# Respacing the first phase's visits that generate the per-sample adapter weights

A Trainium2 kernel in Tile, reviewed for correctness before it was run.

## The reference

~~~python
import numpy as np
import jax
import jax.numpy as jnp
def _softmax(x, axis=-1):
    return jax.nn.softmax(x, axis=axis)
def _gelu(x):
    return jax.nn.gelu(x, approximate=True)
def _silu(x):
    return jax.nn.silu(x)
def _sigmoid(x):
    return jax.nn.sigmoid(x)
def _layernorm(x, axis=-1, eps=1e-05):
    m = jnp.mean(x, axis=axis, keepdims=True)
    v = jnp.var(x, axis=axis, keepdims=True)
    return (x - m) / jnp.sqrt(v + eps)
def _scatter_add(tgt, idx, src, axis=0):
    return tgt.at[idx].add(src)
def _segment_sum(src, seg, n):
    return jax.ops.segment_sum(src, seg, n)
kernel_name = 'mk_cond_seq_d4_seqx_r4_36b2bd'
def setup_inputs(seed: int=0):
    np.random.seed(seed)
    _w = jnp.asarray
    def _rec_inputs():
        import jax
        import jax.numpy as jnp
        _rk = jax.random.key(seed)
        x = -0.0003929 + 0.9999 * jax.random.normal(jax.random.fold_in(_rk, 1), (64, 64, 256), jnp.float32)
        _lenS = 64 - jax.random.randint(jax.random.fold_in(_rk, 7), (64,), 0, max(1, 64 // 4) + 1, jnp.int32)
        _lenS2 = 64 - jax.random.randint(jax.random.fold_in(_rk, 8), (64,), 0, max(1, 64 // 4) + 1, jnp.int32)
        cond_256 = -0.0209273 + 1.04763 * jax.random.normal(jax.random.fold_in(_rk, 11), (64, 64), jnp.float32)
        return (x, cond_256)
    x, cond_256 = _rec_inputs()
    def _L0_cond_setup():
        import jax, jax.numpy as jnp
        import numpy as np
        EPS = 1e-06
        def act_quant(x):
            scale = 127.0 / jnp.clip(jnp.max(jnp.abs(x), axis=-1, keepdims=True), 1e-05, None)
            return jnp.clip(jnp.round(x * scale), -128.0, 127.0) / scale
        def weight_quant(w):
            scale = 1.0 / jnp.clip(jnp.mean(jnp.abs(w)), 1e-05, None)
            return jnp.clip(jnp.round(w * scale), -1.0, 1.0) / scale
        key = jax.random.key(seed)
        k0, k1, k2, k3, k4 = jax.random.split(key, 5)
        B, S, D, FF, C = (4, 1024, 256, 1024, 64)
        return {'x': jax.random.normal(k0, (B, S, D), jnp.float32), 'cond': jax.random.normal(k1, (B, C), jnp.float32), 'norm_w': jax.random.normal(k2, (D, C), jnp.float32) * 0.02, 'up_w': jax.random.normal(k3, (2 * FF, D), jnp.float32) * 0.02, 'down_w': jax.random.normal(k4, (D, FF), jnp.float32) * 0.02}
    _L0_cond_all = _L0_cond_setup()
    _L0_cond_in = {k: v for k, v in _L0_cond_all.items() if k in ('norm_w', 'up_w', 'down_w')}
    del _L0_cond_all
    def _L1_cond_setup():
        import jax, jax.numpy as jnp
        import numpy as np
        from math import sqrt
        D_MODEL = 256
        N_HEADS = 16
        D_T = 64
        D_HID = 4 * D_MODEL
        EPS = 1e-06
        def _rmsnorm(x):
            return x * jax.lax.rsqrt(jnp.mean(x * x, axis=-1, keepdims=True) + EPS)
        def _ada_rmsnorm(x, t, gamma_w, beta_w):
            gamma = (t @ gamma_w.T)[:, None, :]
            beta = (t @ beta_w.T)[:, None, :]
            return gamma * _rmsnorm(x) + beta
        def _attention(x, W_q, W_k, W_v, W_o):
            b, l, dm = x.shape
            d_head = dm // N_HEADS
            scale = sqrt(N_HEADS / dm)
            def split(y):
                return y.reshape(b, l, N_HEADS, d_head).transpose(0, 2, 1, 3)
            q = split(x @ W_q.T)
            k = split(x @ W_k.T)
            v = split(x @ W_v.T)
            attn = jax.nn.softmax(scale * jnp.einsum('bnqd,bnkd->bnqk', q, k), axis=-1)
            o = jnp.einsum('bnqk,bnkd->bnqd', attn, v)
            o = o.transpose(0, 2, 1, 3).reshape(b, l, dm)
            return o @ W_o.T
        def _swiglu(x, gate_w, hidden_w, out_w, out_b):
            return jax.nn.silu(x @ gate_w.T) * (x @ hidden_w.T) @ out_w.T + out_b
        key = jax.random.key(seed)
        ks = jax.random.split(key, 16)
        s = 0.02
        inp = {'x': jax.random.normal(ks[0], (4, 512, D_MODEL), dtype=jnp.float32), 't': jax.random.normal(ks[1], (4, D_T), dtype=jnp.float32), 'attn_gamma_w': jax.random.normal(ks[2], (D_MODEL, D_T), dtype=jnp.float32) * s, 'attn_beta_w': jax.random.normal(ks[3], (D_MODEL, D_T), dtype=jnp.float32) * s, 'W_q': jax.random.normal(ks[4], (D_MODEL, D_MODEL), dtype=jnp.float32) * s, 'W_k': jax.random.normal(ks[5], (D_MODEL, D_MODEL), dtype=jnp.float32) * s, 'W_v': jax.random.normal(ks[6], (D_MODEL, D_MODEL), dtype=jnp.float32) * s, 'W_o': jax.random.normal(ks[7], (D_MODEL, D_MODEL), dtype=jnp.float32) * s, 'attn_alpha_w': jax.random.normal(ks[8], (D_MODEL, D_T), dtype=jnp.float32) * s, 'ffn_gamma_w': jax.random.normal(ks[9], (D_MODEL, D_T), dtype=jnp.float32) * s, 'ffn_beta_w': jax.random.normal(ks[10], (D_MODEL, D_T), dtype=jnp.float32) * s, 'gate_w': jax.random.normal(ks[11], (D_HID, D_MODEL), dtype=jnp.float32) * s, 'hidden_w': jax.random.normal(ks[12], (D_HID, D_MODEL), dtype=jnp.float32) * s, 'out_w': jax.random.normal(ks[13], (D_MODEL, D_HID), dtype=jnp.float32) * s, 'out_b': jnp.zeros((D_MODEL,), dtype=jnp.float32), 'ffn_alpha_w': jax.random.normal(ks[14], (D_MODEL, D_T), dtype=jnp.float32) * s}
        return inp
    _L1_cond_all = _L1_cond_setup()
    _L1_cond_in = {k: v for k, v in _L1_cond_all.items() if k in ('attn_gamma_w', 'attn_beta_w', 'W_q', 'W_k', 'W_v', 'W_o', 'attn_alpha_w', 'ffn_gamma_w', 'ffn_beta_w', 'gate_w', 'hidden_w', 'out_w', 'out_b', 'ffn_alpha_w')}
    del _L1_cond_all
    def _L2_cond_setup():
        import jax, jax.numpy as jnp
        import numpy as np
        EPS = 1e-05
        key = jax.random.key(seed)
        k1, k2, k3, k4 = jax.random.split(key, 4)
        b, t, d, num_con = (8, 1024, 256, 64)
        return {'input': jax.random.normal(k1, (b, t, d), dtype=jnp.float32), 'convInfo': jax.random.normal(k2, (b, num_con), dtype=jnp.float32), 'weight': jnp.ones((d,), dtype=jnp.float32), 'bias': jnp.zeros((d,), dtype=jnp.float32), 'lin_w': jax.random.normal(k3, (d, num_con), dtype=jnp.float32) * (1.0 / np.sqrt(num_con)), 'lin_b': jax.random.normal(k4, (d,), dtype=jnp.float32) * 0.01}
    _L2_cond_all = _L2_cond_setup()
    _L2_cond_in = {k: v for k, v in _L2_cond_all.items() if k in ('weight', 'bias', 'lin_w', 'lin_b')}
    del _L2_cond_all
    def _L3_cond_setup():
        import jax, jax.numpy as jnp
        import numpy as np
        DIM = 256
        BN = 128
        H = 64
        DELTA_SCALE = 0.1
        key = jax.random.key(seed)
        ks = jax.random.split(key, 10)
        B, L = (16, 512)
        def init(k, shape, fan_in):
            bound = 1.0 / np.sqrt(fan_in)
            return jax.random.uniform(k, shape, jnp.float32, -bound, bound)
        return {'x': jax.random.normal(ks[0], (B, L, DIM), jnp.float32), 'h_lang': jax.random.normal(ks[1], (B, H), jnp.float32), 'Wd': init(ks[2], (BN, DIM), DIM), 'bd': init(ks[3], (BN,), DIM), 'Wu': init(ks[4], (DIM, BN), BN), 'bu': init(ks[5], (DIM,), BN), 'Wdd': init(ks[6], (BN * DIM, H), H), 'bdd': init(ks[7], (BN * DIM,), H), 'Wdu': init(ks[8], (DIM * BN, H), H), 'bdu': init(ks[9], (DIM * BN,), H)}
    _L3_cond_all = _L3_cond_setup()
    _L3_cond_in = {k: v for k, v in _L3_cond_all.items() if k in ('Wd', 'bd', 'Wu', 'bu', 'Wdd', 'bdd', 'Wdu', 'bdu')}
    del _L3_cond_all
    return {'x': x, 'cond_256': cond_256, 'L0_cond_norm_w': _L0_cond_in['norm_w'], 'L0_cond_up_w': _L0_cond_in['up_w'], 'L0_cond_down_w': _L0_cond_in['down_w'], 'L1_cond_attn_gamma_w': _L1_cond_in['attn_gamma_w'], 'L1_cond_attn_beta_w': _L1_cond_in['attn_beta_w'], 'L1_cond_W_q': _L1_cond_in['W_q'], 'L1_cond_W_k': _L1_cond_in['W_k'], 'L1_cond_W_v': _L1_cond_in['W_v'], 'L1_cond_W_o': _L1_cond_in['W_o'], 'L1_cond_attn_alpha_w': _L1_cond_in['attn_alpha_w'], 'L1_cond_ffn_gamma_w': _L1_cond_in['ffn_gamma_w'], 'L1_cond_ffn_beta_w': _L1_cond_in['ffn_beta_w'], 'L1_cond_gate_w': _L1_cond_in['gate_w'], 'L1_cond_hidden_w': _L1_cond_in['hidden_w'], 'L1_cond_out_w': _L1_cond_in['out_w'], 'L1_cond_out_b': _L1_cond_in['out_b'], 'L1_cond_ffn_alpha_w': _L1_cond_in['ffn_alpha_w'], 'L2_cond_weight': _L2_cond_in['weight'], 'L2_cond_bias': _L2_cond_in['bias'], 'L2_cond_lin_w': _L2_cond_in['lin_w'], 'L2_cond_lin_b': _L2_cond_in['lin_b'], 'L3_cond_Wd': _L3_cond_in['Wd'], 'L3_cond_bd': _L3_cond_in['bd'], 'L3_cond_Wu': _L3_cond_in['Wu'], 'L3_cond_bu': _L3_cond_in['bu'], 'L3_cond_Wdd': _L3_cond_in['Wdd'], 'L3_cond_bdd': _L3_cond_in['bdd'], 'L3_cond_Wdu': _L3_cond_in['Wdu'], 'L3_cond_bdu': _L3_cond_in['bdu']}
def reference(x, cond_256, L0_cond_norm_w, L0_cond_up_w, L0_cond_down_w, L1_cond_attn_gamma_w, L1_cond_attn_beta_w, L1_cond_W_q, L1_cond_W_k, L1_cond_W_v, L1_cond_W_o, L1_cond_attn_alpha_w, L1_cond_ffn_gamma_w, L1_cond_ffn_beta_w, L1_cond_gate_w, L1_cond_hidden_w, L1_cond_out_w, L1_cond_out_b, L1_cond_ffn_alpha_w, L2_cond_weight, L2_cond_bias, L2_cond_lin_w, L2_cond_lin_b, L3_cond_Wd, L3_cond_bd, L3_cond_Wu, L3_cond_bu, L3_cond_Wdd, L3_cond_bdd, L3_cond_Wdu, L3_cond_bdu):
    import jax
    import jax.numpy as jnp
    def _L0_cond_ref(x, cond, norm_w, up_w, down_w):
        import jax, jax.numpy as jnp
        import numpy as np
        EPS = 1e-06
        def act_quant(x):
            scale = 127.0 / jnp.clip(jnp.max(jnp.abs(x), axis=-1, keepdims=True), 1e-05, None)
            return jnp.clip(jnp.round(x * scale), -128.0, 127.0) / scale
        def weight_quant(w):
            scale = 1.0 / jnp.clip(jnp.mean(jnp.abs(w)), 1e-05, None)
            return jnp.clip(jnp.round(w * scale), -1.0, 1.0) / scale
        scale = cond @ norm_w.T + 1.0
        ms = jnp.mean(x * x, axis=-1, keepdims=True)
        h = x * (scale[:, None, :] * jax.lax.rsqrt(ms + EPS))
        u = h @ up_w.T
        val, gate = jnp.split(u, 2, axis=-1)
        h = val * jax.nn.gelu(gate, approximate=False)
        hq = h + jax.lax.stop_gradient(act_quant(h) - h)
        wq = down_w + jax.lax.stop_gradient(weight_quant(down_w) - down_w)
        y = hq @ wq.T
        return y + x
    def _L1_cond_ref(x, t, attn_gamma_w, attn_beta_w, W_q, W_k, W_v, W_o, attn_alpha_w, ffn_gamma_w, ffn_beta_w, gate_w, hidden_w, out_w, out_b, ffn_alpha_w):
        import jax, jax.numpy as jnp
        import numpy as np
        from math import sqrt
        D_MODEL = 256
        N_HEADS = 16
        D_T = 64
        D_HID = 4 * D_MODEL
        EPS = 1e-06
        def _rmsnorm(x):
            return x * jax.lax.rsqrt(jnp.mean(x * x, axis=-1, keepdims=True) + EPS)
        def _ada_rmsnorm(x, t, gamma_w, beta_w):
            gamma = (t @ gamma_w.T)[:, None, :]
            beta = (t @ beta_w.T)[:, None, :]
            return gamma * _rmsnorm(x) + beta
        def _attention(x, W_q, W_k, W_v, W_o):
            b, l, dm = x.shape
            d_head = dm // N_HEADS
            scale = sqrt(N_HEADS / dm)
            def split(y):
                return y.reshape(b, l, N_HEADS, d_head).transpose(0, 2, 1, 3)
            q = split(x @ W_q.T)
            k = split(x @ W_k.T)
            v = split(x @ W_v.T)
            attn = jax.nn.softmax(scale * jnp.einsum('bnqd,bnkd->bnqk', q, k), axis=-1)
            o = jnp.einsum('bnqk,bnkd->bnqd', attn, v)
            o = o.transpose(0, 2, 1, 3).reshape(b, l, dm)
            return o @ W_o.T
        def _swiglu(x, gate_w, hidden_w, out_w, out_b):
            return jax.nn.silu(x @ gate_w.T) * (x @ hidden_w.T) @ out_w.T + out_b
        a_alpha = (t @ attn_alpha_w.T)[:, None, :]
        x = x + a_alpha * _attention(_ada_rmsnorm(x, t, attn_gamma_w, attn_beta_w), W_q, W_k, W_v, W_o)
        f_alpha = (t @ ffn_alpha_w.T)[:, None, :]
        return x + f_alpha * _swiglu(_ada_rmsnorm(x, t, ffn_gamma_w, ffn_beta_w), gate_w, hidden_w, out_w, out_b)
    def _L2_cond_ref(input, convInfo, weight, bias, lin_w, lin_b):
        import jax, jax.numpy as jnp
        import numpy as np
        EPS = 1e-05
        mean = jnp.mean(input, axis=-1, keepdims=True)
        var = jnp.mean(jnp.square(input - mean), axis=-1, keepdims=True)
        out = (input - mean) * jax.lax.rsqrt(var + EPS) * weight + bias
        tar_bias = jnp.tanh(convInfo @ lin_w.T + lin_b)[:, None, :]
        out = out + tar_bias
        return out * weight + bias
    def _L3_cond_ref(x, h_lang, Wd, bd, Wu, bu, Wdd, bdd, Wdu, bdu):
        import jax, jax.numpy as jnp
        import numpy as np
        DIM = 256
        BN = 128
        H = 64
        DELTA_SCALE = 0.1
        B, L, D = x.shape
        dWd = ((h_lang @ Wdd.T + bdd) * DELTA_SCALE).reshape(B, BN, D)
        dWu = ((h_lang @ Wdu.T + bdu) * DELTA_SCALE).reshape(B, D, BN)
        Wd_b = Wd + dWd
        Wu_b = Wu + dWu
        down = jax.nn.relu(jnp.einsum('bld,bnd->bln', x, Wd_b) + bd)
        up = jnp.einsum('bln,bdn->bld', down, Wu_b) + bu
        return x + up
    x = _L0_cond_ref(x, cond_256, L0_cond_norm_w, L0_cond_up_w, L0_cond_down_w)
    x = _L1_cond_ref(x, cond_256, L1_cond_attn_gamma_w, L1_cond_attn_beta_w, L1_cond_W_q, L1_cond_W_k, L1_cond_W_v, L1_cond_W_o, L1_cond_attn_alpha_w, L1_cond_ffn_gamma_w, L1_cond_ffn_beta_w, L1_cond_gate_w, L1_cond_hidden_w, L1_cond_out_w, L1_cond_out_b, L1_cond_ffn_alpha_w)
    x = _L2_cond_ref(x, cond_256, L2_cond_weight, L2_cond_bias, L2_cond_lin_w, L2_cond_lin_b)
    x = _L3_cond_ref(x, cond_256, L3_cond_Wd, L3_cond_bd, L3_cond_Wu, L3_cond_bu, L3_cond_Wdd, L3_cond_bdd, L3_cond_Wdu, L3_cond_bdu)
    return x
_drawn_inputs = setup_inputs
def setup_inputs(seed=0):
    import zlib
    import numpy as np
    out = dict(_drawn_inputs(seed))
    spreads = {'L1_cond_out_b': (0.0, 0.56), 'L2_cond_weight': (1.0, 0.2), 'L2_cond_bias': (0.0, 0.1)}
    factors = {'L0_cond_norm_w': 8.0,
     'L0_cond_up_w': 2.742,
     'L0_cond_down_w': 2.742,
     'L1_cond_attn_gamma_w': 8.0,
     'L1_cond_attn_beta_w': 8.0,
     'L1_cond_W_q': 8.0,
     'L1_cond_W_k': 8.0,
     'L1_cond_W_v': 8.0,
     'L1_cond_W_o': 8.0,
     'L1_cond_attn_alpha_w': 8.0,
     'L1_cond_ffn_gamma_w': 8.0,
     'L1_cond_ffn_beta_w': 8.0,
     'L1_cond_gate_w': 8.0,
     'L1_cond_hidden_w': 8.0,
     'L1_cond_out_w': 8.0,
     'L1_cond_ffn_alpha_w': 3.976,
     'L2_cond_lin_b': 8.0,
     'L3_cond_bd': 4.322}
    for name, (base, spread) in spreads.items():
        noise = np.random.default_rng([zlib.crc32(name.encode()), seed]).standard_normal(out[name].shape)
        drawn = base * np.exp(spread * noise) if base else spread * noise
        out[name] = jnp.asarray(drawn.astype(out[name].dtype))
    for name, factor in factors.items():
        out[name] = (out[name] * factor).astype(out[name].dtype)
    return out
~~~

## The kernel before

This version passed the check below.

Parts that the change does not touch are left out, as marked.

~~~python
from contextlib import ExitStack
import concourse.bass as bass
import concourse.tile as tile
from concourse import mybir
from concourse.masks import make_identity
from concourse._compat import with_exitstack
F32 = mybir.dt.float32
F32R = mybir.dt.float32r
BF16 = mybir.dt.bfloat16
AF = mybir.ActivationFunctionType
ALU = mybir.AluOpType
AX = mybir.AxisListType
PSUM = bass.MemoryType.PSUM
DRAM = bass.MemoryType.DRAM
P = 128
NB = 64
L = 64
D = 256
NTOK = NB * L
T = 512
NBLK = NTOK // T
BB = T // L
TT = T // P
FF = 1024
BN = 128
X1 = 5
MAGIC = 12582912.0
V_NORM, V_AG, V_AB, V_AA, V_FG, V_FB, V_FA, V_LIN = range(8)
@with_exitstack
def tile_kernel(ctx: ExitStack, tc, xT, x, condT, cw, upT, downT, qkvT, woT, ghT, outT_w,
                vecs, rows, g1, g2, gb, out):
    nc = tc.nc
    const = ctx.enter_context(tc.tile_pool(name="const", bufs=1))
    wts = ctx.enter_context(tc.tile_pool(name="wts", bufs=1))
    main = ctx.enter_context(tc.tile_pool(name="main", bufs=1))
    dram = ctx.enter_context(tc.tile_pool(name="dram", bufs=1, space=DRAM))
    x1d = dram.tile([NTOK, D], F32, name="x1d")
    x2d = dram.tile([NTOK, D], F32, name="x2d")
    alphad = dram.tile([3, NB, D], F32, name="alphad")
    s1d = dram.tile([2, NB, 128, BN], F32, name="s1d")
    s2d = dram.tile([2, NB, 64, D], F32, name="s2d")
    pools = {}
    side = ExitStack()
    pools["kv"] = side.enter_context(tc.tile_pool(name="kv", bufs=1, side="right"))
    phase = ExitStack()
    pools["a"] = phase.enter_context(tc.tile_pool(name="a", bufs=1))
    pools["ps"] = phase.enter_context(tc.tile_pool(name="psa", bufs=1, space=PSUM))
    pools["tags"] = dict(mm=8)
    uid = [0]
    def bank(tag):
# ... lines 51 to 54 left out
        return pools["ps"].tile([P, 512], F32, tag=tag, bufs=tags[tag], name=f"{tag}_{uid[0]}")
    def banks(tag, n):
        uid[0] += 1
        return pools["ps"].tile([P, n, 512], F32, tag=tag, bufs=pools["tags"][tag], name=f"{tag}_{uid[0]}")
    def block(name):
        return main.tile([P, TT, D], F32, tag="x1", bufs=X1, name=name)
# ... lines 61 to 68 left out
    E = mybir.EngineType
# ... lines 70 to 72 left out
    ident = const.tile([P, P], F32, name="ident")
    make_identity(nc, ident)
    idle = const.tile([P, P], F32, name="idle")
    nhalf = const.tile([P, TT], F32, name="nhalf")
    nc.vector.memset(idle, 0.0)
    nc.gpsimd.memset(nhalf, -0.5)
    ct = const.tile([P, NB], F32, name="ct")
    cwn = main.tile([64, D], F32, tag="st", bufs=2, name="cwn")
    nc.sync.dma_start(out=ct[0:64], in_=condT)
    nc.scalar.dma_start(out=cwn, in_=cw[:, V_NORM, :])
    gl = pools["a"].tile([P, NB], F32, name="gl")
    cv = const.tile([P, 8, 2, NB], F32, name="cv")
    vc = const.tile([P, 7, 2], F32, name="vc")
    w2 = const.tile([P, 2], F32, name="w2")
    par = const.tile([P, 2], F32, name="par")
# ... lines 88 to 98 left out
    def cond_load():
        bo = crest["bo"] = pools["a"].tile([NB, D], F32, name="bo")
# ... lines 101 to 104 left out
        cwt = crest["w"] = pools["kv"].tile([P, TT, 2, 8, 32], F32, tag="vb", bufs=2, name="cwt")[:, :2].rearrange("p a e h d -> p (a e) (h d)")
# ... lines 106 to 108 left out
    def cond_rest():
        part = const.tile([P, 1], mybir.dt.int32, name="part")
        nc.gpsimd.iota(part, pattern=[[0, 1]], base=0, channel_multiplier=1)
        pbit = const.tile([P, 1], mybir.dt.int32, name="pbit")
        nc.vector.tensor_scalar(pbit, part, 16, None, ALU.bitwise_and)
        pf = const.tile([P, 1], F32, name="pf")
# ... lines 115 to 119 left out
        al = main.tile([NB, 3, D], F32, tag="xn", bufs=1, name="al")
# ... lines 121 to 136 left out
        th = main.tile([P, 2, NB], F32, tag="st", bufs=2, name="th")
# ... lines 138 to 144 left out
    class Splitter:
# ... lines 146 to 150 left out
        def load(self):
            if self.todo:
                hi, lo, v, c, js = self.todo.pop(0)
                uid[0] += 1
                st = main.tile([P, 512], F32, tag="st", bufs=2, name=f"st{uid[0]}")[:, :js.stop - js.start]
# ... lines 156 to 163 left out
    def two(pool, name, kc, n):
        return [pool.tile([P, kc, n], F32R, name=f"{name}{k}") for k in range(2)]
    qkv = two(wts, "qkv", 2, 3 * D)
    wo = two(wts, "wo", 2, D)
    def rsqrt(ss, scale, eps, name, n=TT):
        ms = main.tile([P, TT], F32, tag="ms", bufs=2, name=f"ms_{name}")
        nc.gpsimd.tensor_scalar(ms[:, :n], ss, scale, eps, ALU.mult, ALU.add)
        rs = main.tile([P, TT], F32, tag="rs", bufs=2, name=f"rs_{name}")
        nc.gpsimd.tensor_tensor(rs[:, :n], ms[:, :n], nhalf[:, :n], ALU.pow)
        return rs
    def rms(xb, name):
        ss = main.tile([P, TT], F32, tag="ss", bufs=2, name=f"ss{name}")
        for t in range(TT):
            junk = main.tile([P, D], F32, tag="junk", bufs=1, name=f"junk{name}_{t}")
            nc.scalar.activation(junk, xb[:, t], AF.Square, accum_out=ss[:, t:t + 1])
        return rsqrt(ss, 1.0 / D, 1e-6, name)
    def parts(name):
        return [main.tile([P, 2, T], F32R, tag=k, bufs=2, name=f"{k}{name}") for k in ("xh", "xl")]
# ... lines 182 to 184 left out
    def norm_tm(xb, rs, name, scalar=False):
        xn = main.tile([P, TT, D], F32, tag="xn", bufs=1, name=f"xn{name}")
# ... lines 187 to 192 left out
    def norm_turn(xn, hl, i, c, vg, vb):
# ... lines 194 to 197 left out
        xg = main.tile([P, T], F32, tag="xg", bufs=2, name=f"xg{uid[0]}")
# ... lines 199 to 203 left out
    def load_rows(which, tag, i):
        at = pools["bc"].tile([P, TT, D], F32, tag=tag, bufs=1, name=f"rows{which}_{i}")
# ... lines 206 to 209 left out
    GC = 512
    gen_left = [(g, sd, k) for g, sd in ((g1, s1d), (g2, s2d)) for k in range(16384 // (2 * GC))]
    gen_loaded, gen_made, gen_staged, gen_halves, gen_count = [], [], [], [], [0]
    def gen_load(after=None):
        if gen_left:
# ... lines 215 to 217 left out
            gt = pools["a"].tile([P, 2 * GC], F32, tag="gt", bufs=4, name=f"gt{uid[0]}")
# ... lines 219 to 231 left out
    def gen_stage():
        if gen_made:
            pb, dst = gen_made.pop(0)
            uid[0] += 1
            k = gen_count[0]
            gen_count[0] += 1
            if k == 0:
                gen_halves.append(pools["kv"].tile([P, 2, 2, GC], F32, tag="kb", bufs=2, name="stgs"))
            stg = pools["kv"].tile([P, 2, GC], F32, tag="qf", bufs=2, name=f"stg{k}") if k % 2 else gen_halves[0][:, k // 2 % 2]
            for s in range(2):
                nc.scalar.copy(stg[:, s], pb[s])
            gen_staged.append((stg, dst))
    def gen_store():
        if gen_staged:
            stg, dst = gen_staged.pop(0)
            for c in range(2):
                nc.gpsimd.dma_start(out=dst[:, :, c * GC:(c + 1) * GC], in_=stg[c * 64:(c + 1) * 64])
    def l0(hooks):
        pool = pools["a"]
        up = two(pool, "up", 2, 2 * FF)
        wq = pool.tile([P, 8, D], BF16, name="wq")
        sa = const.tile([P, 2], F32, name="sa")
        sb = const.tile([P, 4], F32, name="sb")
        wm = sb[:, 1:2]
        blk, til = {}, {}
        ups, xfs = {}, {}
        def load_up(j, queue, chunks=slice(0, 2)):
            if j not in ups:
                ups[j] = main.tile([P, 2, 512], F32, tag="x1", bufs=X1, name=f"upst{j}")
            queue.dma_start(out=ups[j][:, chunks],
                            in_=upT.rearrange("(c p) n -> p c n", p=P)[:, chunks, j * 512:(j + 1) * 512])
        def half_hi(j, c):
            nc.scalar.copy(up[0][:, c, j * 512:(j + 1) * 512], ups[j][:, c])
        def half_lo(j, c):
            js = slice(j * 512, (j + 1) * 512)
            nc.vector.tensor_tensor(up[1][:, c, js], ups[j][:, c], up[0][:, c, js].bitcast(F32), ALU.subtract)
        def ternary_load():
            wd = pools["kv"].tile([P, 8, D], F32, tag="kb", bufs=2, name="wd")
            til["wd"] = [wd[:, 4 * j:4 * j + 4] for j in range(2)]
            for j in range(2):
                nc.gpsimd.tensor_copy(wd[:, 4 * j, 0:1], ups[1][:, j, 0:1])
            for j in range(2):
                nc.sync.dma_start(out=til["wd"][j], in_=downT.rearrange("(f p) d -> p f d", p=P)[:, 4 * j:4 * j + 4, :])
        def ternary():
            for j in range(2):
                wj = main.tile([P, 4, D], F32, tag="xn", bufs=1, name=f"wj{j}")
                nc.scalar.activation(wj, til["wd"][j], AF.Abs, accum_out=sa[:, j:j + 1])
        def ternary_rest():
            wd, ones = til.pop("wd"), til.pop("ones")
            pb = bank("mm")
            nc.tensor.matmul(pb[:, 0:2], lhsT=ones, rhs=sa, start=True, stop=True)
            nc.vector.tensor_reduce(sb[:, 0:1], pb[:, 0:2], AX.X, ALU.add)
            nc.vector.tensor_scalar(sb[:, 1:2], sb[:, 0:1], 1.0 / (FF * D), 1e-5, ALU.mult, ALU.max)
            nc.vector.reciprocal(sb[:, 2:3], sb[:, 1:2])
            for j in range(2):
                wj = main.tile([P, 4, D], F32, tag="xn", bufs=1, name=f"wk{j}")
                nc.vector.tensor_scalar(wj, wd[j], sb[:, 2:3], MAGIC, ALU.mult, ALU.add)
                nc.vector.tensor_scalar(wj, wj, -MAGIC, 1.0, ALU.add, ALU.min)
                nc.vector.tensor_scalar(wq[:, 4 * j:4 * j + 4, :], wj, -1.0, None, ALU.max)
        def prep_load(i):
            xf = pool.tile([P, 2, T], F32, tag="xf", bufs=1, name=f"xf{i}")
            xt = None if i == 0 else block(f"xt{i}")
            xfs[i] = xf
            blk[i] = [xt, None, parts(f"l0_{i}"), None]
            src = xT.rearrange("(c p) t -> p c t", p=P)[:, :, i * T:(i + 1) * T]
            if i == 0:
                for c in range(2):
                    nc.sync.dma_start(out=xf[:, c, :T // 2], in_=src[:, c, :T // 2])
            else:
                nc.sync.dma_start(out=xf, in_=src)
                if i == 1:
                    nc.gpsimd.tensor_copy(xt[:, 0, 0:1], ups[1][:, 0, 0:1])
                nc.sync.dma_start(out=xt, in_=tok(x, i))
        def rest_load():
            xf = xfs[0]
            ups[3] = main.tile([P, 2, 512], F32, tag="x1", bufs=X1, name="upst3")
            ups[1] = main.tile([P, 2, 512], F32, tag="x1", bufs=X1, name="upst1")
            xt = blk[0][0] = block("xt0")
            nc.gpsimd.tensor_copy(ups[3][0:64, 0, 0:1], cwn[:, 0:1])
            load_up(3, nc.sync)
            nc.sync.dma_start(out=xt, in_=tok(x, 0))
            load_up(1, nc.sync)
            nc.sync.dma_start(out=xf[:, :, T // 2:], in_=xT.rearrange("(c p) t -> p c t", p=P)[:, :, T // 2:T])
            nc.sync.dma_start(out=ct[64:128], in_=condT)
        def prep_parts(i, bs=slice(0, BB)):
            xf, hl = xfs[i], blk[i][2]
            ts = slice(bs.start * L, bs.stop * L)
            xss = []
            for c in range(2):
                xs = main.tile([P, T], F32, tag="xg", bufs=2, name=f"xs{i}_{c}_{bs.start}")[:, ts]
                nc.vector.tensor_tensor(b3(xs), b3(xf[:, c, ts]), bc(V_NORM, c, i, bs), ALU.mult)
                xss.append(xs)
            for c in range(2):
                yield
                nc.scalar.copy(hl[0][:, c, ts], xss[c])
                nc.vector.tensor_tensor(hl[1][:, c, ts], xss[c], hl[0][:, c, ts].bitcast(F32), ALU.subtract)
        def prep_scale(i):
            blk[i][1] = rms(blk[i][0], f"l0_{i}")
        def first(tiles, ch):
            for n in tiles:
                if ch == 0:
                    til[n] = pool.tile([P, FF], F32, tag="h", bufs=2, name=f"h{n}")
                til[n, ch] = bank("up"), bank("up")
            for k, off in enumerate((FF, 0)):
                o = slice(off + ch * 512, off + (ch + 1) * 512)
                for c in range(2):
                    for x, w in ((0, 0), (0, 1), (1, 0)):
                        for n in tiles:
                            ts = slice(n % TT * P, (n % TT + 1) * P)
                            nc.tensor.matmul(til[n, ch][k], lhsT=blk[n // TT][2][x][:, c, ts], rhs=up[w][:, c, o],
                                             start=c + x + w == 0, stop=c + x == 2)
        def upper(n, ch, part=None):
            i, t = divmod(n, TT)
            xt, rs, (xh, xl), _ = blk[i]
            ts = slice(t * P, (t + 1) * P)
            if ch == 0 and part is None:
                til[n] = pool.tile([P, FF], F32, tag="h", bufs=2, name=f"h{n}")
            h = til[n]
            if part is None:
                til[n, ch] = pg, pv = bank("up"), bank("up")
                for dst, off in ((pg, FF), (pv, 0)):
                    o = slice(off + ch * 512, off + (ch + 1) * 512)
                    for c in range(2):
                        mm3(dst, (xh[:, c, ts], xl[:, c, ts]), (up[0][:, c, o], up[1][:, c, o]), c == 0, c == 1)
            pg, pv = til.pop((n, ch))
            g = pool.tile([P, 512], F32, tag="g", bufs=2, name=f"g{n}_{ch}")
            nc.scalar.activation(g, pg, AF.Gelu, scale=rs[:, t:t + 1])
            nc.vector.scalar_tensor_tensor(h[:, ch * 512:(ch + 1) * 512], pv, rs[:, t:t + 1], g,
                                           ALU.mult, ALU.mult)
        def quant(n):
            h = til[n]
            am = pool.tile([P, 4], F32, tag="am", bufs=6, name=f"am{n}")
            nc.vector.tensor_reduce(am[:, 0:1], h, AX.X, ALU.max, apply_absolute_value=True)
            nc.vector.tensor_scalar(am[:, 1:2], am[:, 0:1], 1e-5, 1.0 / 127.0, ALU.max, ALU.mult)
            nc.vector.reciprocal(am[:, 2:3], am[:, 1:2])
            nc.vector.tensor_scalar(h, h, am[:, 2:3], MAGIC, ALU.mult, ALU.add)
            q = pool.tile([P, FF], BF16, tag="q", bufs=3, name=f"q{n}")
            nc.vector.tensor_scalar(q, h, -MAGIC, 127.0, ALU.add, ALU.min)
            qt = pool.tile([P, 8, P], BF16, tag="qt", bufs=5, name=f"qt{n}")
            nc.sync.dma_start_transpose(out=qt, in_=q)
            til[n] = (am, qt)
        def lower(n):
            i, t = divmod(n, TT)
            am, qt = til.pop(n)
            if t == 0 and i > 0:
                blk[i][3] = block(f"x1_{i}")
            xt, x1 = blk[i][0], blk[i][3]
            nc.vector.tensor_scalar(am[:, 3:4], am[:, 1:2], wm, None, ALU.mult)
            py = bank("mm")
            for f in range(8):
                nc.tensor.matmul(py[:, :D], lhsT=qt[:, f, :], rhs=wq[:, f, :], start=f == 0, stop=f == 7)
            nc.vector.scalar_tensor_tensor(x1[:, t], py[:, :D], am[:, 3:4], xt[:, t], ALU.mult, ALU.add)
            if t == TT - 1:
                nc.gpsimd.dma_start(out=tok(x1d, i), in_=x1)
                del blk[i]
        def warm(n):
            pb = bank("mm")
            for _ in range(n):
                nc.tensor.matmul(pb[:, :P], lhsT=idle, rhs=idle, start=True, stop=True)
        for c in range(2):
            load_up(2, nc.scalar, slice(c, c + 1))
        prep_load(0)
        til["ones"] = pool.tile([P, P], F32, name="ones")
        nc.scalar.activation(sa, nhalf[:, 0:2], AF.Gelu)
        nc.gpsimd.memset(til["ones"], 1.0)
        for c in range(2):
            load_up(0, nc.scalar, slice(c, c + 1))
        rest_load()
        warm(6)
        half_hi(2, 0)
        cond_norm()
        warm(5)
        for c in range(2):
            xs = main.tile([P, T], F32, tag="xg", bufs=2, name=f"xs0_{c}_0")[:, :T // 2]
            (xh, xl), ts = blk[0][2], slice(0, T // 2)
            nc.vector.tensor_tensor(b3(xs), b3(xfs[0][:, c, ts]), bc(V_NORM, c, 0, slice(0, BB // 2)), ALU.mult)
            nc.scalar.copy(xh[:, c, ts], xs)
            half_lo(2, c)
            nc.vector.tensor_tensor(xl[:, c, ts], xs, xh[:, c, ts].bitcast(F32), ALU.subtract)
            if c == 0:
                half_hi(2, 1)
        for c in range(2):
            half_hi(0, c)
            half_lo(0, c)
        first((0, 1), 0)
        for j in (3, 1):
            if j == 1:
                prep_scale(0)
            for c in range(2):
                half_hi(j, c)
                half_lo(j, c)
        first((0, 1), 1)
        others = prep_parts(0, slice(BB // 2, BB))
        next(others)
        upper(0, 0, "rest")
        for _ in others:
            pass
        upper(1, 0, "rest")
        nc.vector.tensor_scalar(gl, ct, 0.1, None, ALU.mult)
        ordered.close()
        ordered.enter_context(tc.manual_schedule(engines=engines))
        N = NBLK * TT
        visits = (5, 9, 12, 15, 18, 21, 24, 27)
        for n in range(N + 2):
            if n < N:
                if n > 1:
                    upper(n, 0)
                if n == 0:
                    ternary_load()
                if n in visits:
                    for _ in range(4):
                        gen_make()
                        gen_stage()
                for _ in range(0 if n == 4 else 2 if n in visits and (n + 3 in visits or n == visits[-1]) else 1):
                    gen_load(ups[1][:, n % 2, n:n + 1] if n < 4 else None)
                    gen_store()
                upper(n, 1, "rest" if n < 2 else None)
                if n == 1:
                    ternary()
                    blk[0][3] = block("x1_0")
                if n == 4:
                    ternary_rest()
                if n % TT == 0 and n // TT + 1 < NBLK:
                    prep_load(n // TT + 1)
                if n % TT == 1 and n // TT + 1 < NBLK:
                    for _ in prep_parts(n // TT + 1):
                        pass
                if n % TT == 2 and n // TT + 1 < NBLK:
                    prep_scale(n // TT + 1)
            if n == N - 1:
                quant(n)
            for hook in hooks.get(n, ()):
                hook()
            if n < N - 1 and n != 5:
                quant(n)
            if n > 4:
                for k in range({5: 0, N + 1: N - 1}.get(n, n - 3), {N: N - 1, N + 1: N}.get(n, n - 2)):
                    lower(k)
            if n == 5:
                quant(n)
    ablk, units = {}, {}
    def a_start(i):
        a_load(i)
        a_begin(i)
        a_scale(i)
    def a_load(i):
        x1 = block(f"ax1_{i}")
        nc.sync.dma_start(out=x1, in_=tok(x1d, i))
        ablk[i] = dict(x1=x1)
    def a_begin(i):
        ablk[i]["rs"] = rms(ablk[i]["x1"], f"a{i}")
    def a_scale(i):
        ablk[i]["n"] = norm_tm(ablk[i]["x1"], ablk[i]["rs"], f"a{i}", i > 1)
    def a_norm(i, c):
        norm_fm(*ablk[i]["n"], i, c, V_AG, V_AB)
    def a_val(i, tp):
        kv, vx = pools["kv"], pools["vx"]
        xh, xl = ablk[i]["n"][1]
        pv = bank("mm")
        for u in range(2):
            ts = slice((2 * tp + u) * P, (2 * tp + u + 1) * P)
            for c in range(2):
                mm3(pv[:, u * D:(u + 1) * D], (xh[:, c, ts], xl[:, c, ts]),
                    (qkv[0][:, c, 2 * D:], qkv[1][:, c, 2 * D:]), c == 0, c == 1)
        for e in range(2):
            nc.scalar.copy(vx[:, 2 * tp:2 * tp + 2, e, :, e * 16:(e + 1) * 16],
                           pv.rearrange("p (u e h d) -> p u e h d", u=2, e=2, d=16)[:, :, e])
        if tp == 0:
            return
        vb = kv.tile([P, TT, 2, 8, 32], F32, tag="vb", bufs=2, name=f"vb{i}")
        for e in range(2):
            for h in range(2):
                nc.sync.dma_start(out=vb[e * 64:(e + 1) * 64, :, h], in_=vx[h * 64:(h + 1) * 64, :, e])
        ablk[i]["vb"] = vb
        ablk[i]["qf"] = kv.tile([P, 2, T], F32, tag="qf", bufs=2, name=f"qf{i}")
        ablk[i]["kb"] = kv.tile([P, 2, BB, 2, L], F32, tag="kb", bufs=2, name=f"kb{i}")
    def a_qk(i, m, which):
        xh, xl = ablk[i]["n"][1]
        dst = bank("mm")
        o = slice(which * D + m * P, which * D + (m + 1) * P)
        for c in range(2):
            mm3(dst, (qkv[0][:, c, o], qkv[1][:, c, o]), (xh[:, c], xl[:, c]), c == 0, c == 1)
        if which == 0:
            nc.scalar.copy(ablk[i]["qf"][:, m], dst)
        else:
            for e in range(2):
                nc.scalar.activation(ablk[i]["kb"][:, m, :, e, :], b3(dst), AF.Copy, scale=par[:, e:e + 1])
    def a_ahead(i, k):
        [lambda: a_norm(i, 0), lambda: a_norm(i, 1), lambda: a_val(i, 0), lambda: a_val(i, 1),
         lambda: a_qk(i, 0, 1), lambda: a_qk(i, 0, 0), lambda: a_qk(i, 1, 1), lambda: a_qk(i, 1, 0)][k]()
    def a_score(w):
        i, tp = w // 2, w % 2
        pool = pools["b"]
        qf, kb = ablk[i]["qf"], ablk[i]["kb"]
        pS = banks("S", 4)
        for u in range(2):
            for m in range(2):
                for j in range(4):
                    js = slice(32 * j, 32 * (j + 1))
                    for h in range(2):
                        b = 4 * tp + 2 * u + h
                        nc.tensor.matmul(pS[h * 64:(h + 1) * 64, j, (2 * u + m) * P:(2 * u + m + 1) * P],
                                         lhsT=qf[js, m, b * L:(b + 1) * L],
                                         rhs=kb[js, m, b].rearrange("p e l -> p (e l)"),
                                         start=True, stop=True, tile_position=(32 * j, 64 * h))
        units[w] = dict(pS=pS, ex=[], pts=[], mx=pool.tile([P, 2, 32], F32, tag="mx", bufs=2, name=f"mx{w}"))
    def a_shift(w, e):
        pool, U = pools["b"], units[w]
        sv = U["pS"][:, 2 * e:2 * e + 2].rearrange("p j (a l) -> p (j a) l", l=L)
        ms = U["mx"][:, 0, 16 * e:16 * e + 16]
        nc.vector.tensor_reduce(ms, sv, AX.X, ALU.max)
        ex = pool.tile([P, 16, L], F32, tag="ex2", bufs=2, name=f"ex{w}_{e}")
        nc.vector.tensor_tensor(ex, sv, ms.unsqueeze(2).broadcast_to([P, 16, L]), ALU.subtract)
        U["ex"].append(ex)
    def a_exp(w, e):
        ex = units[w]["ex"][e]
        nc.scalar.activation(ex, ex, AF.Exp, scale=0.25)
    def a_sum(w, e):
        pool, U = pools["b"], units[w]
        nc.vector.tensor_reduce(U["mx"][:, 1, 16 * e:16 * e + 16], U["ex"][e], AX.X, ALU.add)
    def a_recip(w):
        pool, U = pools["b"], units[w]
        rz = U["rz"] = pool.tile([P, 4, 4, 2], F32, tag="rz", bufs=2, name=f"rz{w}")
        nc.vector.reciprocal(rz, U["mx"][:, 1].rearrange("p (j a h) -> p a j h", j=4, h=2))
    def a_rows(w):
        rp = units[w]["rp"] = pools["b"].tile([P, 32, 16], F32, tag="rp", bufs=1, name=f"rp{w}")
        nc.scalar.copy(rp, units[w]["rz"].rearrange("p a j h -> p (a j h)").unsqueeze(2).broadcast_to([P, 32, 16]))
    def a_turn(w, e):
        U = units[w]
        pv = U["ex"][e].rearrange("p (b h) l -> p b (h l)", h=2)
        pt = pools["b"].tile([P, 2, 512], F32, tag="pts", bufs=2, name=f"pts{w}_{e}")
        for k in range(2):
            pT = bank("mm")
            for a in range(4):
                nc.tensor.transpose(pT[:, a * P:(a + 1) * P], pv[:, 4 * k + a], ident)
            if w % 2 == 1 and k == 1:
                nc.vector.tensor_copy(pt[:, k], pT)
            else:
                nc.scalar.copy(pt[:, k], pT)
        U["pts"].append(pt)
    def a_weigh(w):
        i, tp = w // 2, w % 2
        pool = pools["b"]
        U = units.pop(w)
        pts, rp = U["pts"], U["rp"]
        po, vb = bank("po"), ablk[i]["vb"]
        for u in range(2):
            for m in range(2):
                for h in range(2):
                    o = (2 * u + m) * P + h * 64
                    for j in range(4):
                        nc.tensor.matmul(po[32 * j:32 * (j + 1), o:o + 64],
                                         lhsT=vb[:, 2 * tp + u, h, 4 * m + j, :], rhs=pts[j // 2][:, j % 2, o:o + 64],
                                         start=True, stop=True, tile_position=(0, 32 * j))
        of = pool.tile([P, 512], F32, tag="of", bufs=1, name=f"of{w}")
        nc.scalar.copy(of, po)
        pr = bank("mm")
        for a in range(4):
            nc.tensor.transpose(pr[:, a * P:(a + 1) * P], rp[:, 8 * a:8 * a + 8].rearrange("p h d -> p (h d)"), ident)
        nc.vector.tensor_tensor(of, of, pr, ALU.mult)
        units[w, "f"] = of
    def a_parts(w):
        pool = pools["b"]
        of = units.pop((w, "f"))
        oh = pool.tile([P, 512], F32R, tag="oh", bufs=3, name=f"oh{w}")
        ol = pool.tile([P, 512], F32R, tag="ol", bufs=3, name=f"ol{w}")
        nc.scalar.copy(oh, of)
        (nc.vector if w == 2 * NBLK - 1 else nc.gpsimd).tensor_tensor(ol, of, oh.bitcast(F32), ALU.subtract)
        units[w, "o"] = (oh, ol)
    def a_project(w):
        i, tp = w // 2, w % 2
        oh, ol = (o.rearrange("p (u c q) -> p u c q", u=2, c=2) for o in units.pop((w, "o")))
        if tp == 0:
            ablk[i]["x2"] = block(f"ax2_{i}")
        x1, at, x2 = ablk[i]["x1"], ablk[i]["at"], ablk[i]["x2"]
        py = bank("mm")
        for u in range(2):
            for c in range(2):
                mm3(py[:, u * D:(u + 1) * D], (oh[:, u, c], ol[:, u, c]), (wo[0][:, c], wo[1][:, c]),
                    c == 0, c == 1)
        dst = x2[:, 2 * tp:2 * tp + 2]
        nc.vector.tensor_tensor(dst, py.rearrange("p (t d) -> p t d", d=D), at[:, 2 * tp:2 * tp + 2], ALU.mult)
        nc.gpsimd.tensor_tensor(dst, dst, x1[:, 2 * tp:2 * tp + 2], ALU.add)
        if tp == 1:
            nc.gpsimd.dma_start(out=tok(x2d, i), in_=x2)
            del ablk[i]
    fblk, fun = {}, {}
    KEPT = (8 * NBLK - 4, 8 * NBLK - 3)
    LAST = 8 * NBLK - 1
    def f_start(i):
        f_load(i)
        f_begin(i)
        f_scale(i)
    def f_load(i):
        x2 = block(f"fx2_{i}")
        nc.sync.dma_start(out=x2, in_=tok(x2d, i))
        fblk[i] = dict(x2=x2)
    def f_begin(i):
        fblk[i]["rs"] = rms(fblk[i]["x2"], f"f{i}")
    def f_scale(i):
        fblk[i]["n"] = norm_tm(fblk[i]["x2"], fblk[i]["rs"], f"f{i}", True)
    def f_norm(i, c):
        norm_fm(*fblk[i]["n"], i, c, V_FG, V_FB)
# ... lines 635 to 652 left out
    def f_inner(n):
        pg, pv = f_products(n)
        sg = main.tile([P, T], F32, tag="st", bufs=2, name=f"sg{n}")
# ... lines 656 to 670 left out
    def f_parts(n, sg):
# ... lines 672 to 676 left out
        else:
            h_hi = pool.tile([P, T], F32R, tag="oh", bufs=3, name=f"hhi{n}")
            h_lo = pool.tile([P, T], F32R, tag="ol", bufs=3, name=f"hlo{n}")
# ... lines 680 to 702 left out
    def f_scaled(i, k):
        B = fblk[i]
        if k == 0:
            B["x3"] = block(f"x3_{i}")
            B["st"] = pools["c"].tile([P, TT, 6], F32, tag="bst", bufs=2, name=f"bst{i}")
            B["mv"] = pools["c"].tile([P, TT, 2], F32, tag="bmv", bufs=2, name=f"bmv{i}")
        s = slice(2 * k, 2 * k + 2)
        nc.vector.tensor_tensor(B["x3"][:, s], B["acc"][k].rearrange("p (t d) -> p t d", d=D), B["at"][:, s], ALU.mult)
    def f_added(i, k):
        B = fblk[i]
        s = slice(2 * k, 2 * k + 2)
        nc.vector.tensor_tensor(B["x3"][:, s], B["x3"][:, s], B["x2"][:, s], ALU.add)
    def f_stats(i, k):
        B = fblk[i]
# ... lines 717 to 719 left out
    def f_center(i, tiles, rs):
        B, n, t0 = fblk[i], len(tiles), tiles[0]
        nm = pools["c"].tile([P, TT], F32, tag="nm", bufs=2, name=f"nm{i}_{t0}")
# ... lines 723 to 725 left out
    def f_weights(i, which):
        pool = pools["c"]
        B = fblk[i]
        B[which] = []
        for k in range(2):
            bs = slice(i * BB + 4 * k, i * BB + 4 * k + 4)
            if which == "wd":
                w = pool.tile([P, 4, 2, BN], F32, tag="wd", bufs=4, name=f"wd{i}_{k}")
                for c in range(2):
                    nc.sync.dma_start(out=w[:, :, c, :], in_=s1d[c, bs].rearrange("b d n -> d b n"))
            else:
                w = pool.tile([P, 4, D], F32, tag="wu", bufs=4, name=f"wu{i}_{k}")
# ... lines 738 to 748 left out
    def f_adapt(i, c):
        B = fblk[i]
        if c == 0:
            B["x4"] = pools["c"].tile([P, 2, T], F32, tag="x4", bufs=2, name=f"x4_{i}")
# ... lines 753 to 757 left out
    def f_turn(i, k):
        B = fblk[i]
        if k == 0:
            B["x4"] = pools["c"].tile([P, 2, T], F32, tag="x4", bufs=2, name=f"x4_{i}")
# ... lines 762 to 766 left out
        H = T // 2
# ... lines 768 to 772 left out
    def f_down(i, half=None):
        B = fblk[i]
        if half in (None, 0):
            B["dn"] = pools["c"].tile([P, T], F32, tag="dn", bufs=1, name=f"dn{i}")
# ... lines 777 to 786 left out
    def f_up_products(i, half=None, between=lambda pus: None):
        B = fblk[i]
# ... lines 789 to 803 left out
    def f_up_store(i, pus, half=None, chunks=range(2)):
        B = fblk[i]
        if half in (None, 0) and chunks[0] == 0:
            B["yo"] = pools["c"].tile([P, 2, T], F32, tag="yo", bufs=1, name=f"yo{i}") if i + 1 < NBLK else \
                main.tile([P, 2, T], F32, tag="xn", bufs=1, name=f"yo{i}")
# ... lines 809 to 814 left out
    def f_last(i):
        B = fblk[i]
# ... lines 817 to 842 left out
    vx = pools["vx"] = pools["kv"].tile([P, TT, 2, 8, 32], F32, name="vx")
# ... lines 844 to 864 left out
    fw = ctx.enter_context(tc.tile_pool(name="fw", bufs=1, reuse_waits="tile"))
    pools["b"] = pools["bc"] = ctx.enter_context(tc.tile_pool(name="b", bufs=1, reuse_waits="tile"))
    phase = ExitStack()
    pools["ps"] = phase.enter_context(tc.tile_pool(name="psb", bufs=1, space=PSUM, reuse_waits="tile"))
# ... lines 869 to 873 left out
    N = NBLK * 8
    W = 2 * NBLK
    def rooms():
        kv = pools["kv"]
        k0 = kv.tile([P, 2, 2, T], F32, tag="kb", bufs=2, name="keep0")
        k1 = kv.tile([P, 2, T], F32, tag="qf", bufs=2, name="keep1")
# ... lines 880 to 943 left out
    pools["ps"] = ctx.enter_context(tc.tile_pool(name="psc", bufs=1, space=PSUM, reuse_waits="tile"))
# ... lines 945 to 969 left out
    pools["c"] = ctx.enter_context(tc.tile_pool(name="c", bufs=1, side="right", reuse_waits="tile"))
    bias = pools["bias"] = pools["c"].tile([P, 2, D], F32, name="bias")
    gbt = pools["c"].tile([P, 4, D], F32, tag="yo", bufs=1, name="gbt")
# ... lines 973 to 1041 left out
def kernel(x, cond_256, L0_cond_norm_w, L0_cond_up_w, L0_cond_down_w, L1_cond_attn_gamma_w,
# ... lines 1043 to 1080 left out
    args = {k: nc.dram_tensor(f"in_{k}", v.shape, mybir.dt.from_np(v.dtype), kind="ExternalInput").ap()
            for k, v in arrays.items()}
    args["out"] = nc.dram_tensor("out_y", (D, NTOK), F32, kind="ExternalOutput").ap()
# ... lines 1084 to 1089 left out
~~~

## The change

The per-sample adapter deltas (`s1d`, `s2d`) are generated during the first layer's token loop, four pieces at each of eight visits, in between the feed-forward tiles. The change moves the later visits from every third step to a mix of three- and four-step gaps, so that the extra matmuls and ScalarE copies spread over the whole loop up to its end. Loads and stores keep their trickle of one per step, with two at a visit followed by a short gap and at the last visit.

~~~diff
--- before.py
+++ after.py
@@ -430,9 +430,9 @@
         nc.vector.tensor_scalar(gl, ct, 0.1, None, ALU.mult)
         ordered.close()
         ordered.enter_context(tc.manual_schedule(engines=engines))
         N = NBLK * TT
-        visits = (5, 9, 12, 15, 18, 21, 24, 27)
+        visits = (5, 9, 13, 16, 20, 23, 26, 30)
         for n in range(N + 2):
             if n < N:
                 if n > 1:
                     upper(n, 0)
~~~

## The check

The check is the build for the chip, then a run in the instruction-level simulator with its race detector on. The run must end, and the outputs must be finite and agree with the reference within bounds. The ways it can end:

A. it passes
B. a data race: two accesses to the same memory (SBUF, PSUM or DRAM) that nothing orders, a PSUM bank conflict among them
C. a semaphore race: a wait that different increments can meet, or an increment or clear that is not ordered with a wait and can change what the wait sees
D. deadlock or hang: instructions wait on each other for ever, whether the build finds the cycle, the simulator stops, or the run times out
E. NaN or inf turns up in an output or on the way
F. wrong values: finite, but they differ from the reference by more than the check allows
G. a read of memory that was never written or still holds another tile's data, or an access out of bounds
H. the build refuses the kernel: no space, an operand or instruction that the hardware rules do not allow, or a check of the builder such as low-precision accumulation
I. the chip stops the program with an error

## The review, before the run

The tuple `visits` drives three things: when `gen_make`/`gen_stage` run, how many `gen_load`/`gen_store` pairs each step issues, and which step counts as last. N = NBLK * TT = 32. `gen_left` holds 2 * 16384/1024 = 32 pieces, and eight visits of four makes give 32, so the number of makes still matches.

**Loads, `gt` with `bufs=4`.**
- Steps 0–3 load four and step 4 loads none. The visit at 5 uses four.
- Steps 5–8 give 1+1+1+1, since 8 is not a visit. Steps 9–12 give four, since 12 is no longer a visit.
- Steps 13–15 give 2+1+1, since 16 is a visit. Steps 16–19 give four.
- Steps 20–22 and 23–25 give 2+1+1 each. Steps 26–29 give four.
- Every visit finds exactly four tiles loaded. Makes come before loads in a step, so at most four `gt` tiles are live. This is safe.

**Staging reuse.**
- Even pieces share the two halves of `gen_halves[0]`; odd pieces take `qf` with `bufs=2`, so there are four places in all.
- The load counts above are also the store counts, so each batch up to the one at 26 is fully stored before the next visit. Tile orders the reuse of `stg` behind the store's read.
- `gen_store` issues on gpsimd and does not itself wait for a later ScalarE copy; no cycle is seen in the code shown.

**PSUM.** `gen_make` and `gen_stage` alternate inside `for _ in range(4)`, so `gen_made` holds one piece at a time, as before. Tile orders bank reuse; no new race or conflict is seen.

**End of the loop.** This is the doubtful place. The whole generation block sits under `if n < N:`, so steps 32 and 33 issue no store.
- Before: the last visit was 27. Stores were 2 at 27 (`n == visits[-1]`), 1 at 28 and 1 at 29, which makes four, with two steps to spare.
- After: the last visit is 30 and stages pieces k = 28..31. Step 30 stores two and step 31 stores one, which makes three.
- `gen_staged` is FIFO and was empty on entry to step 30, because the batch from 26 drained at 26–29. Piece k = 31 therefore stays in the Python list: its matmuls and its `nc.scalar.copy` into `stg31` are emitted, but its `dma_start` is not.
- A last visit at 29 would just have fitted (2+1+1).

Piece 31 is the last of the `g2`/`s2d` entries. It holds 1024 of the 16384 columns in each half, which is four rows of 256 in `s2d[2, NB, 64, D]`, for every sample. `s2d` is a DRAM tile with no other writer in the shown code. The `wu` branch of `f_weights` fills its tile for the up projection, which contracts over all 128 bottleneck rows, so eight unwritten rows would reach every token's output. Unwritten memory holds NaN in the simulator, so the outcome is non-finite data rather than a small error.

Tile cannot repair this. The store was never traced, so there is no dependency to enforce, and the other pieces' writes make the DRAM tile look populated.

Only a drain after or inside `l0` could close it, such as a hook calling `gen_store` or a loop over `gen_staged` in the lines left out. The version before needed none, since its stores ended at step 29, and none is visible.

**Numerics and shapes.** Piece order, slices and dtypes are unchanged. The constants `gl`, `ct`, `sa`, `sb` are untouched. `quant`, `lower` and the `prep_*` calls depend on n alone. The special cases n == 4 and n == 5 still match the first visit at 5.

**Least trust:** the store count after `visits[-1]`, three calls for four staged pieces. The first symptom should be NaN as the adapter weights are read or used; a report of a read of unwritten DRAM is the close alternative.

A 0.23, B 0.02, C 0.01, D 0.03, E 0.40, F 0.05, G 0.24, H 0.01, I 0.01

Forecast: E

## The result

The version produced NaN or inf.

~~~text
NonfiniteError: s2d_70 has 4096 nan elements, 6.25%
~~~

## Why

**The fault is a count: the last visit stages four pieces, and only three store calls remain after it.** The changed line is `visits = (5, 9, 13, 16, 20, 23, 26, 30)`. Each visit runs `gen_make()` and `gen_stage()` four times, and `gen_stage` appends to `gen_staged`. The only call that empties that list in the code shown is `gen_store()`. It sits under `if n < N:` with N = 32, so it last runs at step 31.

Stores per step follow `0 if n == 4 else 2 if n in visits and (n + 3 in visits or n == visits[-1]) else 1`. With the new tuple:

| Visit | Stores until the next visit | Total |
|---|---|---|
| 5 | 5–8: 1+1+1+1 | 4 |
| 9 | 9–12: 1+1+1+1 | 4 |
| 13 | 13–15: 2+1+1 | 4 |
| 16 | 16–19: 1+1+1+1 | 4 |
| 20 | 20–22: 2+1+1 | 4 |
| 23 | 23–25: 2+1+1 | 4 |
| 26 | 26–29: 1+1+1+1 | 4 |
| 30 | 30–31: 2+1 | **3** |

In the old tuple the last visit was 27, with stores 2+1+1 at steps 27–29, so the list ended empty.

`gen_staged.pop(0)` is first in, first out, so the piece left over is the last one made. `gen_left` lists all sixteen `g1` pieces before the sixteen `g2` pieces, so it is the last piece of `s2d`. Its matmuls and copies were traced, but its two `dma_start` calls never were. Tile had no store to order.

**The message fits this to the element.** In `gen_store` a piece goes out as two DMAs of [64, 2, GC], that is 64 × 2 × 1024 = 131072 elements. `s2d` is [2, NB, 64, D], or 2097152 elements, so one missing piece is 6.25% of it. In one half that is 1024 of 64 × 256 columns per sample, or four rows of 64. The message counts 4096 NaN at 6.25%, so the checked access covers 65536 elements. That fits one half, four samples, 64 rows and 256 columns: 4 × 64 × 256 = 65536, of which 4 × 4 × 256 = 4096 were never written. The `wu` tile in `f_weights`, [P, 4, D], has this size per half. Its load lines are left out, so that the failing read is this load is inferred from the size and from the `wd` branch beside it.

**Repair (none is shown; both not run).** The smallest is to make the last visit 29. Step 26 then meets `n + 3 in visits`, so steps 26–28 give 2+1+1 loads and stores, and steps 29–31 give 2+1+1 stores. That supplies the missing DMA, so it would cure the fault and not merely silence the check. Sturdier is `while gen_staged: gen_store()` at the end of `l0`, which empties the list wherever the last visit falls; earlier batches still have to drain before the next visit, since `gen_stage` reuses the halves of `gen_halves[0]`. The other moved visits have nothing to do with the fault, since each of those batches drains.

**Not settled:** whether either repair fits with the hooks that run late in the loop and may use the same `kv` tags (`qf`, `kb`), and whether anything else in the new spacing would fail behind this. The run ended with this error.

## On a chip

By the code the fault would do harm on a chip too: the missing store leaves part of `s2d` unwritten, and the adapter's up weights would be built from whatever those DRAM bytes held before, for every sample. Nothing shown says what that memory would hold, so the output might be finite but wrong, with no error to flag it; this rests on the code, not on a skill page.

## The review in hindsight

The review was right, in both cause and letter. The step that decided it was counting stores after the last visit instead of only checking that eight visits of four match the 32 pieces: "Step 30 stores two and step 31 stores one, which makes three." It then used the FIFO order to name the piece left behind, the last one of `s2d`, and sized it at four rows of 256 per half for every sample. The run's 6.25% is exactly that share.

It also closed the other batches one by one, which showed that `gen_staged` was empty on entry to step 30. Without that, the number left over would not have been certain.

It weighed a report of unwritten DRAM (G) as the close alternative. What separates the two is only how the simulator announces the read; here it found NaN in the tensor. Its remaining doubt, a drain somewhere in the lines left out, could not be closed from the code shown, and the result shows that no such drain took effect before the read.

## What to carry to other kernels

When a trickle schedule is respaced, balance producer and consumer calls for every batch, and above all for the last one: count the consumer calls left between the final production and the end of the loop. Matching totals of makes and loads says nothing about stores that lag behind them. Work still in a Python-side queue when the loop ends, and not drained later, is never traced, and a framework that orders traced instructions cannot supply it; a drain after the loop traces the leftover, and an assertion that the queue is empty there shows the fault before any run.
